# A change to a kernel

A Trainium2 kernel in Tile. Each change is traced through the code before it is run; then its result is given, and at the end why.

## The inputs

From the reference program:

~~~python
kernel_name = 'mk_prb_d2_jaxref_r4_923ec0'
~~~

The reference program's inputs, by name, type and shape:

~~~text
L0_attn_X: float32 [2, 1024, 512]
L0_attn_Wq: float32 [512, 512]
L0_attn_Wk: float32 [512, 512]
L0_attn_Wv: float32 [512, 512]
L0_attn_Wo: float32 [512, 512]
L0_ffn_w_gate: float32 [2048, 512]
L0_ffn_w_up: float32 [2048, 512]
L0_ffn_w_down: float32 [512, 2048]
L1_attn_Wq: float32 [512, 512]
L1_attn_Wk: float32 [512, 512]
L1_attn_Wv: float32 [512, 512]
L1_attn_Wo: float32 [512, 512]
L1_ffn_gate_w: float32 [1408, 512]
L1_ffn_up_w: float32 [1408, 512]
L1_ffn_down_w: float32 [512, 1408]
L1_ffn_gate_s: float32 [1408]
L1_ffn_up_s: float32 [1408]
L1_ffn_down_s: float32 [512]
~~~

## The kernel

This version passes the check below.

~~~python
from contextlib import ExitStack
import numpy as np
import concourse.bass as bass
import concourse.tile as tile
from concourse import mybir
from concourse.bass import ts
from concourse.masks import make_identity
from concourse._compat import with_exitstack
F32 = mybir.dt.float32
AF = mybir.ActivationFunctionType
ALU = mybir.AluOpType
AX = mybir.AxisListType
PSUM = bass.MemoryType.PSUM
DRAM = bass.MemoryType.DRAM
P = 128
B, T, D, H = 2, 1024, 512, 16
DH = D // H
NT = B * T
TB = 512
QC = T // P
DC = D // P
HG = P // DH
NG = H // HG
QB = 256
NQB = T // QB
SQ = 32
NSQ = QB // SQ
EPS = 1e-5
SCALE = DH ** -0.5
MASKED = -(2.0 ** 100)
HIDDEN = (2048 // P, 1408 // P)
SLICE = 4
LAG = 6
SWAP = ([d ^ 1 for d in range(DH)], [(d + DH // 2) % DH for d in range(DH)])
@with_exitstack
def two_layers(ctx: ExitStack, tc: tile.TileContext, x_in, attn_w, ffn_w, ffn_s, rope, out):
    nc = tc.nc
    ctx.enter_context(tc.manual_schedule())
    def pool(name, bufs, space=None):
        return ctx.enter_context(tc.tile_pool(name=name, bufs=bufs, **({"space": space} if space else {})))
    const = pool("const", 1)
    xp = pool("xp", 1)
    wqk_p = pool("wqk", 1)
    wv_p = pool("wv", 1)
    wo_p = pool("wo", 2)
    tab_p = pool("tab", 1)
    wgu_p = pool("wgu", 2)
    wd_p = pool("wd", SLICE)
    hp = pool("hp", 2 * SLICE)
    qk_p = pool("qk", 2)
    op = pool("op", 2)
    tp = pool("tp", 2 * (LAG + 1))
    acc_p = pool("acc", 1)
    mb_p = pool("mb", 2)
    tmp = pool("tmp", 2)
    small = pool("small", 2)
    dram = pool("dram", 4, DRAM)
    xd = pool("xd", 1, DRAM)
    p_st = pool("p_st", 2, PSUM)
    p_av = pool("p_av", 1, PSUM)
    p_m = pool("p_m", 3, PSUM)
    ident = const.tile([P, P], F32, tag="ident", name="ident")
    make_identity(nc, ident)
    eps = const.tile([P, 1], F32, tag="eps", name="eps")
    nc.gpsimd.memset(eps, EPS)
    ones = const.tile([P, DH], F32, tag="ones", name="ones")
    nc.gpsimd.memset(ones, 1.0)
    gate_s, up_s, down_s = ffn_s
    gs = const.tile([P, gate_s.shape[1]], F32, tag="gs", name="gs")
    us = const.tile([P, up_s.shape[1]], F32, tag="us", name="us")
    ds_ = const.tile([P, D], F32, tag="ds", name="ds")
    phases = [(layer, b) for layer in range(2) for b in range(B)]
    x_mid = [xd.tile([P, D], F32, tag=f"xm{t}", name=f"xm{t}") for t in range(NT // P)]
    x, xnT, oT, qkT, v, tables = {}, {}, {}, {}, {}, {}
    def source(ph, t):
        layer, b = phases[ph]
        return x_in[ts(b * QC + t, P), :] if layer == 0 else x_mid[b * QC + t]
    stats, raw_x = {}, {}
    def load_raw(ph, t):
        if ph == 0:
            raw_x[ph, t] = x[ph, t]
            return
        raw_x[ph, t] = tmp.tile([P, D], F32, tag="xs", name=f"xr{ph}_{t}")
        nc.sync.dma_start(out=raw_x[ph, t], in_=source(ph, t))
    def ln_stats(ph, t):
        tb, q = divmod(t, 4)
        if q == 0:
            stats[ph, tb] = small.tile([P, 4, 2], F32, tag="mv", name=f"mv{ph}_{tb}")
        st = small.tile([P, 6], F32, tag="st", name=f"st{ph}_{t}")
        nc.vector.bn_stats(st, raw_x.pop((ph, t)))
        nc.vector.bn_aggr(stats[ph, tb][:, q, :], st)
        if q == 3:
            rstd = small.tile([P, 4], F32, tag="rstd", name=f"rstd{ph}_{tb}")
            nc.scalar.activation(rstd, stats[ph, tb][:, :, 1], AF.Sqrt, bias=eps)
            nc.vector.reciprocal(rstd, rstd)
            stats[ph, tb] = (stats[ph, tb], rstd)
    normed = {}
    def ln_scale(ph, t):
        tb, q = divmod(t, 4)
        mv, rstd = stats[ph, tb]
        s = raw_x.pop((ph, t))
        n = tmp.tile([P, D], F32, tag="xs", name=f"xn{t}") if ph == 0 else s
        nc.vector.tensor_scalar(n, s, mv[:, q, 0:1], rstd[:, q : q + 1], ALU.subtract, ALU.mult)
        normed[ph, t] = n
    def ln_transpose(ph, t):
        tb, q = divmod(t, 4)
        if q == 0:
            xnT[ph, tb] = xp.tile([P, DC, TB], F32, tag=f"xnT{tb}", name=f"xnT{ph}_{tb}")
        s = normed.pop((ph, t))
        tr = p_m.tile([P, DC, P], F32, tag="m", name=f"tr{ph}_{t}")
        for c in range(DC):
            nc.tensor.transpose(tr[:, c, :], s[:, ts(c, P)], ident)
        nc.scalar.copy(xnT[ph, tb][:, :, ts(q, P)], tr)
    def load_wqk(ph, g, which):
        layer, _ = phases[ph]
        w = wqk_p.tile([P, DC, P], F32, tag=f"w{which}", name=f"w{which}{ph}_{g}")
        src = attn_w[layer]["qk".index(which)]
        nc.sync.dma_start(out=w, in_=src[:, ts(g, P)].rearrange("(c p) e -> p c e", p=P))
        wqk[ph, g, which] = w
    wqk = {}
    def project_qk(ph, g, which, half):
        layer, b = phases[ph]
        name = f"{which}{ph}_{g}"
        if half == 0:
            qkT[ph, g, which] = (wqk[ph, g, which], qk_p.tile([P, T], F32, tag=which, name=f"{name}T"))
        w, dst = qkT[ph, g, which]
        cos, sin = tables[ph]
        ps = p_m.tile([P, TB], F32, tag="m", name=f"ps_{name}_{half}")
        for c in range(DC):
            nc.tensor.matmul(ps, w[:, c, :], xnT[ph, half][:, c, :], start=(c == 0), stop=(c == DC - 1))
        if half == 1 and (ph, g) != (len(phases) - 1, NG - 1):
            load_wqk(*((ph, g + 1) if g + 1 < NG else (ph + 1, 0)), which)
        raw = tmp.tile([P, TB], F32, tag="raw", name=f"raw_{name}_{half}", bufs=1)
        swapped = tmp.tile([P, TB], F32, tag="swapped", name=f"sw_{name}_{half}", bufs=1)
        nc.scalar.activation(raw, ps, AF.Copy, scale=SCALE if which == "q" else 1.0)
        nc.vector.stream_shuffle(swapped, raw, SWAP[layer])
        cols = ts(half, TB)
        nc.gpsimd.tensor_tensor(raw, raw, cos[:, cols], ALU.mult)
        nc.vector.tensor_tensor(swapped, swapped, sin[:, cols], ALU.mult)
        nc.gpsimd.tensor_tensor(dst[:, cols], raw, swapped, ALU.add)
        if (g, which, half) == (NG - 1, "q", 1) and ph + 1 < len(phases):
            load_tables(ph + 1)
    def load_tables(ph):
        layer, b = phases[ph]
        if b > 0:
            tables[ph] = tables[ph - 1]
            return
        ts_ = []
        for n, name in enumerate(("cos", "sin")):
            t = tab_p.tile([P, T], F32, tag=name, name=f"{name}{layer}")
            nc.sync.dma_start(out=t, in_=rope[layer, n])
            ts_.append(t)
        tables[ph] = ts_
    wv = {}
    def load_wv(ph):
        layer, _ = phases[ph]
        wv[ph] = wv_p.tile([P, DC, D], F32, tag="wv", name=f"wv{ph}")
        nc.sync.dma_start(out=wv[ph], in_=attn_w[layer][2].rearrange("(c p) e -> p c e", p=P))
    def project_v(ph, t):
        ps = p_m.tile([P, D], F32, tag="m", name=f"ps_v{ph}_{t}")
        for c in range(DC):
            nc.tensor.matmul(
                ps, xnT[ph, t // 4][:, c, ts(t % 4, P)], wv[ph][:, c, :], start=(c == 0), stop=(c == DC - 1)
            )
        v[ph, t] = xp.tile([P, D], F32, tag=f"v{t}", name=f"v{ph}_{t}")
        nc.scalar.copy(v[ph, t], ps)
        if t == QC - 1 and ph + 1 < len(phases):
            load_wv(ph + 1)
    parts = {}
    def load_x(ph, t):
        layer, b = phases[ph]
        x[ph, t] = xp.tile([P, D], F32, tag=f"x{t}", name=f"x{ph}_{t}")
        nc.sync.dma_start(out=x[ph, t], in_=source(ph, t))
        parts[ph, t] = -(-HIDDEN[layer] // SLICE) + NG
    def onto_x(ph, t, ps):
        layer, b = phases[ph]
        xt = x[ph, t]
        nc.vector.tensor_tensor(xt, ps, xt, ALU.add)
        parts[ph, t] -= 1
        if parts[ph, t] == 0:
            row = b * QC + t
            nc.sync.dma_start(out=x_mid[row] if layer == 0 else out[ts(row, P), :], in_=xt)
            if ph + 1 < len(phases):
                fill.at(now[0] + 1, 0.0, lambda: load_x(ph + 1, t))
    wo = {}
    def load_wo(ph, g):
        layer, _ = phases[ph]
        wo[ph, g] = wo_p.tile([P, D], F32, tag="wo", name=f"wo{ph}_{g}")
        nc.sync.dma_start(out=wo[ph, g], in_=attn_w[layer][3][ts(g, P), :])
    def output(ph, g, t):
        ps = p_m.tile([P, D], F32, tag="m", name=f"ps_o{ph}_{g}_{t}")
        nc.tensor.matmul(ps, oT[ph, g][:, ts(t, P)], wo[ph, g], start=True, stop=True)
        if t == 0 and (ph, g) != (len(phases) - 1, NG - 1):
            load_wo(*((ph, g + 1) if g + 1 < NG else (ph + 1, 0)))
        onto_x(ph, t, ps)
    hT, wd, wgu = {}, {}, {}
    hidden_order = [(ph, k) for ph, (layer, _) in enumerate(phases) for k in range(HIDDEN[layer])]
    def load_gu(ph, k):
        layer, _ = phases[ph]
        for name, src in zip("gu", ffn_w[layer]):
            w = wgu_p.tile([P, DC, P], F32, tag=f"w{name}", name=f"w{name}{ph}_{k}")
            nc.sync.dma_start(out=w, in_=src[:, ts(k, P)].rearrange("(c p) h -> p c h", p=P))
            wgu[ph, k, name] = w
    def hidden(ph, k, tb):
        layer, b = phases[ph]
        ps = {}
        def product(name):
            ps[name] = p_m.tile([P, TB], F32, tag="m", name=f"{name}{ph}_{k}_{tb}")
            for c in range(DC):
                nc.tensor.matmul(
                    ps[name], wgu[ph, k, name][:, c, :], xnT[ph, tb][:, c, :], start=(c == 0), stop=(c == DC - 1)
                )
        def gate():
            n = hidden_order.index((ph, k)) + 1
            if tb == 0:
                if 1 < n < len(hidden_order):
                    load_gu(*hidden_order[n])
                wd[ph, k] = wd_p.tile([P, D], F32, tag="wd", name=f"wd{ph}_{k}")
                nc.sync.dma_start(out=wd[ph, k], in_=ffn_w[layer][2][ts(k, P), :])
            product("g")
            sg = tmp.tile([P, TB], F32, tag="sg", name=f"sg{ph}_{k}_{tb}")
            nc.scalar.activation(sg, ps["g"], AF.Silu, scale=1.0 if layer == 0 else gs[:, k : k + 1])
            ps["sg"] = sg
        def up():
            if tb == 1 and layer == 1:
                nc.gpsimd.tensor_tensor(wd[ph, k], wd[ph, k], ds_, ALU.mult)
            product("u")
            h = hp.tile([P, TB], F32, tag="hT", name=f"hT{ph}_{k}_{tb}")
            if layer == 0:
                nc.vector.tensor_tensor(h, ps["u"], ps["sg"], ALU.mult)
            else:
                nc.vector.scalar_tensor_tensor(h, ps["u"], us[:, k : k + 1], ps["sg"], ALU.mult, ALU.mult)
            hT[ph, k, tb] = h
        return gate, up
    def down(ph, ks, t):
        ps = p_m.tile([P, D], F32, tag="m", name=f"d{ph}_{ks[0]}_{t}")
        for k in ks:
            nc.tensor.matmul(
                ps, hT[ph, k, t // 4][:, ts(t % 4, P)], wd[ph, k], start=(k == ks[0]), stop=(k == ks[-1])
            )
        onto_x(ph, t, ps)
    class Run:
        def __init__(self, ph, g, qb):
            self.ph, self.g, self.qb = ph, g, qb
            self.name = f"{ph}_{g}_{qb}"
            self.steps = qb + 1
            self.s, self.acc = {}, [None, None]
        def scores(self, n):
            qT, kT = qkT[self.ph, self.g, "q"][1], qkT[self.ph, self.g, "k"][1]
            last = n == self.steps - 1
            st = [p_st.tile([P, 2, 4, P], F32, tag="st", name=f"sc{self.name}_{n}_{h2}") for h2 in range(2)]
            for k in range(2):
                off = 1 if last and k == 1 else 0
                for j in range(HG):
                    rows = slice(j * DH, (j + 1) * DH)
                    nc.tensor.matmul(
                        st[j // 2][:, j % 2, 2 * k + off : 2 * k + 2, :],
                        kT[rows, ts(2 * n + k, P)],
                        qT[rows, self.qb * QB + off * P : (self.qb + 1) * QB],
                        start=True,
                        stop=True,
                    )
            if n == 0:
                self.rmax = small.tile([P, NQB, 2, 2, 2, NSQ], F32, tag="rmax", name=f"rmax{self.name}")
            for h2 in range(2):
                s = self.s[n, h2] = tp.tile([P, 2, 4, P], F32, tag="s", name=f"s{self.name}_{n}_{h2}")
                if last:
                    nc.scalar.copy(s[:, :, 0:2, :], st[h2][:, :, 0:2, :])
                    nc.scalar.copy(s[:, :, 3, :], st[h2][:, :, 3, :])
                else:
                    nc.scalar.copy(s, st[h2])
        def mask(self, n):
            for h2 in range(2):
                s = self.s[n, h2]
                nc.gpsimd.memset(s[:, :, 2, :], MASKED)
                for blk in (0, 3):
                    d = s[:, :, blk, :]
                    nc.gpsimd.affine_select(
                        out=d,
                        in_=d,
                        compare_op=ALU.is_ge,
                        fill=MASKED,
                        base=0,
                        pattern=[[0, 2], [1, P]],
                        channel_multiplier=-1,
                    )
        def blocks(self, n):
            for h2 in range(2):
                nc.vector.tensor_reduce(
                    self.rmax[:, n, h2].rearrange("p j k b -> p (j k b)"),
                    self.s[n, h2].rearrange("p j b q -> p (j b q)").rearrange("p (b s) -> p b s", s=SQ),
                    AX.X,
                    ALU.max,
                    apply_transpose=True,
                )
            if n == self.steps - 1:
                self.m1 = small.tile([P, 2, 2, NSQ], F32, tag="m1", name=f"m1_{self.name}")
                two = small.tile([P, NQB, 4, NSQ], F32, tag="two", name=f"two{self.name}")
                flat = self.rmax.rearrange("p n h j k b -> p n (h j) k b")
                nc.vector.tensor_tensor(
                    two[:, : self.steps], flat[:, : self.steps, :, 0, :], flat[:, : self.steps, :, 1, :], ALU.max
                )
                nc.vector.tensor_reduce(
                    self.m1.rearrange("p h j b -> p (h j b)"),
                    two[:, : self.steps].rearrange("p n h b -> p (h b) n"),
                    AX.X,
                    ALU.max,
                )
        def maxima(self):
            tr = p_m.tile([HG * NSQ, P], F32, tag="m", name=f"mtr{self.name}")
            nc.tensor.transpose(tr, self.m1.rearrange("p h j b -> p (h j b)"), ident)
            m2 = small.tile([HG * NSQ, SQ], F32, tag="m2", name=f"m2_{self.name}")
            nc.vector.tensor_reduce(m2, tr.rearrange("c (a p) -> c p a", p=SQ), AX.X, ALU.max)
            md = dram.tile([HG * NSQ, SQ], F32, tag="md", name=f"md{self.name}")
            nc.sync.dma_start(out=md, in_=m2)
            self.mb = mb_p.tile([P, HG, QB], F32, tag="mb", name=f"mb{self.name}")
            nc.sync.dma_start(
                out=self.mb.rearrange("p j q -> p (j q)"),
                in_=md.rearrange("c s -> (c s)").partition_broadcast(P),
            )
        def exps(self, n):
            for h2 in range(2):
                s = self.s[n, h2].rearrange("p j (k b) q -> p j k (b q)", k=2)
                m = self.mb[:, 2 * h2 : 2 * h2 + 2, :].unsqueeze(2).to_broadcast([P, 2, 2, QB])
                nc.vector.tensor_tensor(s, s, m, ALU.subtract)
                nc.scalar.activation(s, s, AF.Exp)
        def summed(self, n, h2):
            if n == 0:
                self.acc[h2] = self.s[0, h2]
                return
            first = self.acc[h2]
            if n == 1:
                self.acc[h2] = acc_p.tile([P, 2, 4, P], F32, tag=f"acc{h2}", name=f"acc{self.name}_{h2}")
            nc.gpsimd.tensor_tensor(self.acc[h2], first, self.s[n, h2], ALU.add)
        def weighted(self, n):
            if n == 0:
                self.av = p_av.tile([P, 2, QB], F32, tag="av", name=f"av{self.name}")
            last = n == self.steps - 1
            for k in range(2):
                off = 1 if last and k == 1 else 0
                for j in range(HG):
                    head = self.g * HG + j
                    nc.tensor.matmul(
                        self.av[j * DH : (j + 1) * DH, 0, off * P :],
                        v[self.ph, 2 * n + k][:, ts(head, DH)],
                        self.s[n, j // 2][:, j % 2, 2 * k + off : 2 * k + 2, :].rearrange("p b q -> p (b q)"),
                        start=(n == 0 and k == 0),
                        stop=(last and k == 1),
                    )
        def total(self):
            for k in range(2):
                for j in range(HG):
                    nc.tensor.matmul(
                        self.av[j * DH : (j + 1) * DH, 1, :],
                        ones,
                        self.acc[j // 2][:, j % 2, 2 * k : 2 * k + 2, :].rearrange("p b q -> p (b q)"),
                        start=(k == 0),
                        stop=(k == 1),
                    )
            self.s = self.acc = None
        def normalise(self):
            if self.qb == 0:
                oT[self.ph, self.g] = op.tile([P, T], F32, tag="oT", name=f"oT{self.ph}_{self.g}")
            sT = tmp.tile([P, NSQ, SQ], F32, tag="sT", name=f"sT{self.name}", bufs=1)
            nc.vector.transpose(sT.rearrange("p b s -> p (b s)"), self.av[:, 1, :])
            rec = small.tile([P, NSQ], F32, tag="rec", name=f"rec{self.name}")
            nc.vector.reciprocal(rec, sT[:, :, 0])
            rT = tmp.tile([P, NSQ, SQ], F32, tag="rT", name=f"rT{self.name}", bufs=1)
            nc.vector.transpose(rT, rec.unsqueeze(2).to_broadcast([P, NSQ, SQ]))
            nc.vector.tensor_tensor(
                oT[self.ph, self.g][:, ts(self.qb, QB)],
                self.av[:, 0, :],
                rT.rearrange("p b s -> p (b s)"),
                ALU.mult,
            )
    runs = [Run(ph, g, qb) for ph in range(len(phases)) for g in range(NG) for qb in range(NQB)]
    steps = [(r, n) for r in runs for n in range(r.steps)]
    per_group = NQB * (NQB + 1) // 2
    per_phase = NG * per_group
    done_at = [LAG + 1 + sum(range(1, t // 2 + 2)) - 1 for t in range(QC)]
    now = [0]
    class Fill:
        def __init__(self):
            self.timed, self.rest = [], []
        def at(self, step, cost, fn):
            self.timed.append((step, cost, fn))
        def add(self, cost, fn, step=0):
            self.rest.append((cost, fn, step))
        def run(self, step, share):
            while True:
                due = next((i for i, item in enumerate(self.timed) if item[0] <= step), None)
                if due is not None:
                    cost, fn = self.timed[due][1:]
                elif self.rest and self.rest[0][2] <= step:
                    cost, fn, _ = self.rest[0]
                else:
                    return
                if cost / 2 > share:
                    return
                if due is not None:
                    self.timed.pop(due)
                else:
                    self.rest.pop(0)
                fn()
                share -= cost
    fill = Fill()
    PROJ = 4.0
    marks = [0]
    def queue_phase(ph):
        layer, b = phases[ph]
        t0 = ph * per_phase
        nxt = ph + 1 if ph + 1 < len(phases) else None
        for g in range(NG):
            if g + 1 < NG:
                for n, (half, w) in enumerate((half, w) for half in range(2) for w in "kq"):
                    fill.at(t0 + g * per_group + 1 + n, PROJ, lambda g=g, w=w, half=half: project_qk(ph, g + 1, w, half))
            for t in range(QC):
                fill.at(t0 + g * per_group + done_at[t], 1.0, lambda g=g, t=t: output(ph, g, t))
        for t in range(QC):
            fill.at(t0 + (3 + t // 2 if ph else 0), PROJ, lambda t=t: project_v(ph, t))
        if nxt:
            for t in range(QC):
                fill.at(t0 + per_phase - 16 + t, 0.0, lambda t=t: load_raw(nxt, t))
                fill.at(t0 + per_phase - 15 + t, 0.0, lambda t=t: ln_stats(nxt, t))
        n = HIDDEN[layer]
        slices = [list(range(k0, min(n, k0 + SLICE))) for k0 in range(0, n, SLICE)]
        for ks in slices:
            parts_ = [part for k in ks for tb in range(2) for part in hidden(ph, k, tb)]
            if (ph, ks[0]) in started:
                parts_ = parts_[started[ph, ks[0]] :]
            work = [(PROJ, fn) for fn in parts_]
            downs = [
                (float(len(ks)), lambda ks=ks, t=t: down(ph, ks, t), t0 - per_phase + 3 * per_group + done_at[t])
                for t in range(QC)
            ]
            if ks is not slices[-1] or nxt is None:
                for item in work + downs:
                    fill.add(*item)
                continue
            for item in work[:-2]:
                fill.add(*item)
            late = work[-2:] + downs
            def raw(t):
                if t < QC:
                    load_raw(nxt, t)
            def scale(t):
                if t < QC:
                    ln_scale(nxt, t)
            fill.add(0.0, lambda: (raw(0), raw(1), scale(0)))
            for t in range(QC):
                def one(t=t):
                    scale(t + 1)
                    ln_transpose(nxt, t)
                    raw(t + 2)
                if t != 4:
                    fill.add(*late.pop(0))
                fill.add(0.7, one)
            for half in range(2):
                for w in "kq":
                    fill.add(PROJ, lambda w=w, half=half: project_qk(nxt, 0, w, half))
            fill.add(0.0, lambda: marks.append(nxt))
            for item in late:
                fill.add(*item)
    def left(ph):
        n = sum(c for s, c, _ in fill.timed if s < (ph + 1) * per_phase)
        for c, _, _ in fill.rest:
            n += c
        return n - (0.0 if ph + 1 == len(phases) or ph + 1 in marks else 8.0)
    started = {(0, 0): 2}
    for t in range(4):
        load_x(0, t)
    for w in "kq":
        load_wqk(0, 0, w)
    for t in range(4, QC):
        load_x(0, t)
    load_gu(0, 0)
    load_tables(0)
    load_wv(0)
    load_gu(0, 1)
    load_wo(0, 0)
    nc.sync.dma_start(out=gs, in_=gate_s)
    nc.sync.dma_start(out=us, in_=up_s)
    nc.sync.dma_start(out=ds_, in_=down_s.partition_broadcast(P))
    first = hidden(0, 0, 0)
    for tb in range(2):
        for t in range(4 * tb, 4 * tb + 4):
            load_raw(0, t)
            ln_stats(0, t)
        for t in range(4 * tb, 4 * tb + 4):
            load_raw(0, t)
            ln_scale(0, t)
            ln_transpose(0, t)
        for w in "kq":
            project_qk(0, 0, w, tb)
        if tb == 0:
            for part in first:
                part()
    total = len(steps)
    ended = None
    for i in range(total + LAG):
        ph = min(i // per_phase, len(phases) - 1)
        now[0] = i
        if i % per_phase == 0 and i < total:
            while ph not in marks:
                fill.run(i - 1, 1.0)
            queue_phase(ph)
        run, n = steps[i] if i < total else (None, 0)
        if run:
            run.scores(n)
        if ended:
            ended.normalise()
            ended = None
        if 0 < i <= total and steps[i - 1][1] == steps[i - 1][0].steps - 1:
            steps[i - 1][0].maxima()
        old, m = steps[i - LAG] if i >= LAG else (None, 0)
        if old:
            old.summed(m, 0)
        if run and n == run.steps - 1:
            run.mask(n)
        if 0 <= i - LAG + 1 < total:
            r, k = steps[i - LAG + 1]
            r.exps(k)
        if run:
            run.blocks(n)
        if old:
            old.summed(m, 1)
        end = total + LAG if ph == len(phases) - 1 else (ph + 1) * per_phase
        fill.run(i, left(ph) / (end - i))
        if old:
            old.weighted(m)
            if m == old.steps - 1:
                old.total()
                ended = old
    ended.normalise()
    now[0] = total + LAG
    while fill.timed or fill.rest:
        fill.run(10**6, 1e3)
def rope_tables():
    pos = np.arange(T, dtype=np.float32)
    half = np.arange(DH // 2, dtype=np.float32)
    base = np.float32(10000.0)
    freq0 = np.power(base, np.float32(-2.0) * half / np.float32(DH))
    freq1 = np.float32(1.0) / np.power(base, half / np.float32(DH // 2))
    d = np.arange(P) % DH
    tables = []
    for freq, pair, first in ((freq0, d // 2, d % 2 == 0), (freq1, d % (DH // 2), d < DH // 2)):
        angles = (freq[pair][:, None] * pos[None, :]).astype(np.float32)
        sign = np.where(first, -1.0, 1.0).astype(np.float32)[:, None]
        tables.append(np.stack([np.cos(angles), np.sin(angles) * sign]))
    return np.ascontiguousarray(np.stack(tables), dtype=np.float32)
def kernel(**inputs):
    import concourse.bacc as bacc
    from concourse.bass_utils import run_bass_kernel_spmd
    a = {k: np.asarray(v) for k, v in inputs.items()}
    arrays = {"x": a["L0_attn_X"].reshape(NT, D), "rope": rope_tables()}
    for layer in range(2):
        for w in "qkvo":
            arrays[f"w{w}{layer}"] = a[f"L{layer}_attn_W{w}"].T
    for layer, form in enumerate(("L0_ffn_w_{}", "L1_ffn_{}_w")):
        for w in ("gate", "up", "down"):
            arrays[f"{w}{layer}"] = a[form.format(w)].T
    for w in ("gate", "up"):
        arrays[f"{w}_s"] = a[f"L1_ffn_{w}_s"].reshape(-1, P).T
    arrays["down_s"] = a["L1_ffn_down_s"]
    arrays = {f"in_{k}": np.ascontiguousarray(v) for k, v in arrays.items()}
    nc = bacc.Bacc("TRN2", target_bir_lowering=False, num_devices=1, dynamic_dma_scratch_size=1024)
    given = {
        k[3:]: nc.dram_tensor(k, v.shape, mybir.dt.from_np(v.dtype), kind="ExternalInput").ap()
        for k, v in arrays.items()
    }
    out = nc.dram_tensor("out", (NT, D), F32, kind="ExternalOutput").ap()
    with tile.TileContext(nc) as tc:
        two_layers(
            tc,
            given["x"],
            [[given[f"w{w}{layer}"] for w in "qkvo"] for layer in range(2)],
            [[given[f"{w}{layer}"] for w in ("gate", "up", "down")] for layer in range(2)],
            [given["gate_s"], given["up_s"], given["down_s"]],
            given["rope"],
            out,
        )
    r = run_bass_kernel_spmd(nc, [arrays], core_ids=[0])
    return r.results[0]["out"].reshape(B, T, D)
~~~

## The check

Each version is built for the chip and then run in the instruction-level simulator with its race detector on. The run must end, and the outputs must be finite and agree with the reference within bounds. A version can fail by a data race, a semaphore race, a deadlock, NaN or inf, wrong values, a read of memory that it has not written, or a refusal by the build. The simulator fills memory that was never written with NaN and refuses most reads of bytes that still belong to an earlier tile. Tile gives a tile its slot at its first write; tiles of one tag take their slots in the order in which the code first writes them, while other ready work may be reordered; a deadlock over slots is found when the kernel is built.

## Change 1, to the kernel above

~~~diff
--- before.py
+++ after.py
@@ -377,7 +377,7 @@
     steps = [(r, n) for r in runs for n in range(r.steps)]
     per_group = NQB * (NQB + 1) // 2
     per_phase = NG * per_group
-    done_at = [LAG + 1 + sum(range(1, t // 2 + 2)) - 1 for t in range(QC)]
+    done_at = [LAG + 1 + sum(range(1, t // 2 + 2)) for t in range(QC)]
     now = [0]
     class Fill:
         def __init__(self):
@@ -420,8 +420,8 @@
             fill.at(t0 + (3 + t // 2 if ph else 0), PROJ, lambda t=t: project_v(ph, t))
         if nxt:
             for t in range(QC):
-                fill.at(t0 + per_phase - 16 + t, 0.0, lambda t=t: load_raw(nxt, t))
-                fill.at(t0 + per_phase - 15 + t, 0.0, lambda t=t: ln_stats(nxt, t))
+                fill.at(t0 + per_phase - 22 + t, 0.0, lambda t=t: load_raw(nxt, t))
+                fill.at(t0 + per_phase - 21 + t, 0.0, lambda t=t: ln_stats(nxt, t))
         n = HIDDEN[layer]
         slices = [list(range(k0, min(n, k0 + SLICE))) for k0 in range(0, n, SLICE)]
         for ks in slices:
~~~

### Trace

1. Hunk 1: `done_at` loses its `- 1`. It times `output` (tags `wo`, `oT`, PSUM tag `m`, tiles `x{t}`) and gates the `down` entries in `fill.rest`. Hunk 2: `load_raw(nxt, t)` moves from `per_phase - 16 + t` to `- 22 + t`, and `ln_stats` from `- 15` to `- 21`. That touches tags `xs`, `mv`, `st`, `rstd` and the DRAM tiles `x_mid`. No shape, engine, tag or buffer count changes.

2. Constants: NQB = 4, so `per_group` = 10 and `per_phase` = 40. `done_at` was 7,7,9,9,12,12,16,16 and becomes 8,8,10,10,13,13,17,17. The raw loads fall at phase offsets 18..25 instead of 24..31, and the statistics at 19..26.

3. Does `output` still follow the write of `oT`? Runs of group 0 end at steps 0, 2, 5, 9. `ended = old` is set LAG = 6 later, and `ended.normalise()` runs one iteration after that: 7, 9, 12, 16, before `fill.run` of the iteration. New outputs come one step after that. For group 3 of the last phase, t=6 is due at 120+30+17 = 167. The loop ends at i = 165, then `ended.normalise()` precedes the draining `fill.run(10**6, 1e3)`, so that last read is covered.

4. Slots of `oT` (2) and `wo` (2). Output t=7 of group g is due at 10g+17, and `oT` of group g+2 is first written at 10g+27. `load_wo` for g+1 is issued by output(g,0) at 10g+8; the slot's former tile, g-1, has its last reader at 10(g-1)+17 = 10g+7, and earlier groups stand earlier in `timed`. Both uses shift together.

5. Could a `down` or `output` of the next phase look up `x[ph, t]` before `load_x`? Output(0,3,7) is now at 47, so `load_x(1,7)` is queued for 48. Output(1,0,7) is at 57. The gate of down(1, first slice, 7) is 40-10+17 = 47, one step too early by itself. However, 16 parts of 4.0 and seven downs of 4.0 stand ahead in `rest`, 92 units, with timed projections and outputs taking about 54 more and old downs up to 12. Phase 1 carries roughly 530 units over 40 steps, about 13 per step, which puts that down near step 51. Phase 2, with 11 hidden blocks, has a smaller share per step and comes later still.

6. Does `load_raw` now read `x_mid` before it is written? For phase 1 the source is `x_in`. For phase 2, reads start at 40+18 = 58, with t=7 at 65. The stores need `parts[0, t] == 0`: last output at 47, and the late downs still left behind the mark head `rest` at step 40. For phase 3, stores finish near 87 and reads start at 98. The write precedes the read in the code with about ten steps spare, and Tile tracks that dependency.

7. Tag `xs` has two slots. In `timed`, entries alternate load t, stats t; at each step stats(t-1) precedes load(t), so about one raw tile is live. `raw_x.pop` frees the key before the later `raw(0)` in `rest` reuses it, and earlier statistics widen that gap.

8. Are the `mv` and `rstd` slots free at offset 19? The two tiles of the current phase are last read by `ln_scale`, queued before `marks.append(nxt)`, thus in the previous phase. The two new tiles therefore wait on finished readers.

9. Can `while ph not in marks: fill.run(i - 1, 1.0)` spin? An entry of 4.0 would never pass a share of 1.0. At the last step of a phase the share is everything left minus 8.0. The entries behind the mark are three downs, 12 units in layer 0 and 9 in layer 1, so everything before the mark fits. Outputs for t=2,3 of group 3 now fall at 40, outside both the count and the due set.

10. Engine operands are unaltered, and PSUM tag `m` keeps its allocate, fill, evacuate pattern. The in-order sync queue sees the stores of `x_mid` ahead of the moved loads, so no slot cycle appears.

11. Weighing: the riskiest access is the earlier read of `x_mid` in phases 1 and 2; the output time 30 + 17 of the preceding phase, offset 7 of the reading one against offset 18, closes it. The lookup in step 5 also keeps a margin. The forecast is a pass.

Verdict before the run: it passes the check (chance of passing: 91 in 100).

### Result

The version deadlocked.

~~~text
DeadlockException: Deadlock detected!
Tile s0_1_0_0_1_985 (needed by I-986, InstTensorCopy from kernel.py::268) is waiting for a slot of tag 's' of pool 'tp' (bufs=14); all of that tag's slots are held by s0_0_2_0_1_539, s0_0_2_1_0_591, s0_0_2_1_1_593, s0_0_2_2_0_641, s0_0_2_2_1_644, s0_0_3_0_0_703, s0_0_3_0_1_705, s0_0_3_1_0_775, s0_0_3_1_1_777, s0_0_3_2_0_839, s0_0_3_2_1_841, s0_0_3_3_0_907, s0_0_3_3_1_910, s0_1_0_0_0_982.
Tile d0_0_5_1036 (needed by I-1037, InstMatmult from kernel.py::238) is waiting for a slot of tag 'm' of pool 'p_m' (bufs=3); all of that tag's slots are held by d0_0_4_1030, ps_o0_0_2_1024, ps_o0_0_3_1027.
If the tiles on a line above must be live at the same time, raise bufs= for their tag or give some of them another tag.
  line 572, in kernel: with tile.TileContext(nc) as tc:
~~~

## Trying a fix

At i=10 `s0_1_0_0_1` needs a fifteenth `s` slot. `s0_0_2_0_1` is held until `old.summed(m, 1)`, which stands on the Pool queue behind `run.mask(n)`, and the mask needs the waiting tile. The old version likely escaped through `weighted(1)`, which frees `s0_0_2_1_0` after the fill. That fill held three downs, one per `m` slot. Dropping `- 1` in `done_at` moved outputs 2 and 3 to step 10, so `d0_0_5` is a fourth `m` tile. Its slots await vector adds behind `run.blocks(n)`, which also needs `s0_1_0_0_1`, and `weighted(1)` stands behind it. A repair can free step 3's slots without this fill. Summing both halves before the mask does so at every group start and keeps the new times; PSUM has no bank left.

~~~diff
--- before.py
+++ after.py
@@ -516,4 +516,5 @@
         if old:
             old.summed(m, 0)
+            old.summed(m, 1)
         if run and n == run.steps - 1:
             run.mask(n)
@@ -523,6 +524,4 @@
         if run:
             run.blocks(n)
-        if old:
-            old.summed(m, 1)
         end = total + LAG if ph == len(phases) - 1 else (ph + 1) * per_phase
         fill.run(i, left(ph) / (end - i))
~~~

Both sums read scores exponentiated one iteration earlier, and the previous run's `total()` has already read the `acc` tile they replace. Step 3's weighted products come at i=9, so both its slots can be freed before the mask and without the fill of i=10. No tile or buffer is added and the sums keep their order of terms. The remaining risk is another queue cycle, hidden so far, around the later outputs or earlier raw loads. Chance of passing: 88 in 100.

The patched version passed the check.

The run confirms that the build no longer deadlocks and the outputs agree; the patched version was not run on a chip. It does not prove the escape through `weighted(1)` or the "three downs", an unprinted budget recount. The patch cures the fault and keeps both timing moves. It gives up starting the mask before the second sum. "At every group start" is too wide: i = 0 has no old step.

## Why change 1 failed

The last reader that frees a slot must not stand on a queue behind work that waits for the tile wanting that slot, unless another slot of the tag comes free without that work. The counts come from `2 * (LAG + 1)` slots and from `first = self.acc[h2]`, which keeps a run's first score tiles alive until its second step is summed.

Before the change, the likely protection was room in tag `m`: TensorE could pass the fill and reach `weighted`, the last reader still owed by the half-0 tile that `old.summed(m, 0)` had already read.

On a chip. The build stops while the instructions are being ordered, so no program exists and nothing reaches a chip.

The trace in hindsight. No step visited tag `s` of pool `tp`. Step 10 concluded that "no slot cycle appears" after looking only at the sync queue and at `m`. It assumed that `m` "keeps its allocate, fill, evacuate pattern" without asking whether the evacuating `onto_x` adds could be stuck behind `blocks`.

Counting `tp` would have shown no spare slot at a group start, so the work that `fill.run` puts ahead of `weighted` mattered. Counting the `m` tiles issued in the fill of step 10 was the second half of that check.

Step 1 listed the tags that the moved calls use, and the later steps stayed inside that list. Step 11 therefore called the earlier read of `x_mid` the riskiest access, which was wrong: the risk lay in the wait for a slot of `s`. The recounts of `done_at`, of the load offsets 18 to 25 and of `oT` and `wo` hold.

To carry over. When a change moves filler work between steps of a software pipeline, count the slots of the pipeline's own rotating tags as well. Check whether the last reader that frees a slot is traced after the write that needs it, behind same-engine work that waits for that write, and whether the filler can block the only other reader that would free one.
